# A change to a kernel

A Trainium2 kernel in Tile. Each change is traced through the code before it is run; then its result is given, and at the end why.

## The inputs

From the reference program:

~~~python
kernel_name = 'mk_conv_seq_d2_conv_nhwc512_17ea09'
~~~

The reference program's inputs, by name, type and shape:

~~~text
x: float32 [8, 32, 32, 512]
L0_conv_gn_scale: float32 [512]
L0_conv_gn_bias: float32 [512]
L0_conv_w_qkv: float32 [512, 1536]
L0_conv_b_qkv: float32 [1536]
L0_conv_w_out: float32 [512, 512]
L0_conv_b_out: float32 [512]
L1_conv_ln_g: float32 [512]
L1_conv_ln_b: float32 [512]
L1_conv_wq: float32 [512, 512]
L1_conv_bq: float32 [512]
L1_conv_wv: float32 [512, 512]
L1_conv_bv: float32 [512]
L1_conv_dw_w: float32 [512, 1, 7, 7]
L1_conv_dw_b: float32 [512]
L1_conv_pw_w: float32 [2, 512, 1, 1]
L1_conv_mq_w: float32 [512, 512]
L1_conv_mq_b: float32 [512]
L1_conv_mk_w: float32 [512, 512]
L1_conv_mk_b: float32 [512]
L1_conv_mv_w: float32 [512, 512]
L1_conv_mv_b: float32 [512]
L1_conv_mo_w: float32 [512, 512]
L1_conv_mo_b: float32 [512]
L1_conv_mlp_w: float32 [512, 512]
L1_conv_mlp_b: float32 [512]
~~~

## The kernel

This version passes the check below. Parts that the changes do not touch are left out, as marked.

~~~python
from contextlib import ExitStack
import concourse.bass as bass
import concourse.tile as tile
from concourse import mybir
from concourse.bass import ds, ts
from concourse.masks import make_identity
from concourse._compat import with_exitstack
F32 = mybir.dt.float32
I32 = mybir.dt.int32
AF = mybir.ActivationFunctionType
ALU = mybir.AluOpType
AX = mybir.AxisListType
PSUM = bass.MemoryType.PSUM
DRAM = bass.MemoryType.DRAM
P = 128
B = 8
H = W = 32
S = H * W
C = 512
NC = C // P
NT = S // P
QB = 512
NQB = S // QB
NQT = QB // P
NH = 8
HD = 64
NHP = NH // 2
GRP = 16
G = 16
NS = G * G
KS = 7
SQ = 32
NSQ = P // SQ
# ... lines 34 to 37 left out
class InOrder:
    class Engine:
        def __init__(self, tc, engine):
            self.tc, self.engine = tc, engine
        def __getattr__(self, name):
            op = getattr(self.engine, name)
# ... lines 44 to 52 left out
class Attention:
# ... lines 54 to 56 left out
    def __init__(self, nc, ident, ps_mm, ps_sc, ps_av, work, dram, n_inv):
        self.n_inv = n_inv
        self.nc, self.ident, self.work, self.dram = nc, ident, work, dram
# ... lines 60 to 64 left out
    def scores(self, u):
        nc, n = self.nc, u["tiles"]
        nk = 2 * QB // n
        if u["at"] == 0:
            self.sums = self.work.tile([P, 2, NQT], F32, tag="sums", name="sums", bufs=3)
        u["sums"] = self.sums
        sc = [self.ps_sc.tile([P, 2 * QB], F32, tag="sc", name="sc") for _ in range(2)]
        for i in range(n):
            for k0 in range(0, nk, QB):
                w = min(QB, nk)
                for m in range(2):
                    for h in range(2):
                        rows = ds(h * HD, HD)
                        nc.tensor.matmul(
                            sc[h][ds(m * HD, HD), ds(i * nk + k0, w)],
                            lhsT=u["q"][rows, ds(i * P + m * HD, HD)],
                            rhs=u["k"][rows, ds(k0, w)],
# ... lines 82 to 90 left out
        for h in range(2):
            e = self.work.tile([P, 2 * QB], F32, tag="e", name="e", bufs=2)
            for i in range(n):
                nc.scalar.activation(
                    e[:, ts(i, nk)], sc[h][:, ts(i, nk)], AF.Exp, bias=nmax[h][:, i : i + 1],
# ... lines 96 to 99 left out
    def moved(self, u, h):
        nc, shape = self.nc, [P, NSQ, NS // P, NQT, SQ]
# ... lines 102 to 106 left out
        there = u["there", h] = self.dram.tile(
            [P, NSQ, NS // P * QB // NSQ], F32, tag="sq_d", name="sq_d", bufs=4
        )
        nc.sync.dma_start(there, sq.rearrange("p s j i q -> p s (j i q)"))
    def taken(self, u, h):
        there, shape = u["there", h], [P, NSQ, NS // P, NQT, SQ]
        u["et", h] = self.work.tile(shape, F32, tag="et", name="et", bufs=2)
        self.nc.sync.dma_start(
            u["et", h].rearrange("p r j i q -> p r (j i q)"),
            there.rearrange("(r k) s x -> (k s) r x", r=NSQ),
        )
    def product(self, u):
        self.av = self.ps_av.tile([P, QB], F32, tag="av", name="av")
        av = self.av.rearrange("p (i r q) -> p r i q", i=NQT, q=SQ)
        nkt = NS // P
        for j in range(nkt):
            for h in range(2):
                self.nc.tensor.matmul(
                    av[ds(h * HD, HD)],
# ... lines 126 to 130 left out
    def share(self, sums):
# ... lines 132 to 137 left out
        self.share_d = self.dram.tile([P, SQ], F32, tag="rs_d", name="rs_d", bufs=3)
        nc.sync.dma_start(self.share_d, turned)
    def spread(self):
        inv = self.work.tile([P, NSQ, NQT, SQ], F32, tag="inv", name="inv", bufs=self.n_inv)
        there = self.share_d.rearrange("(r c) q -> r (c q)", r=NSQ)
        for h in range(2):
            self.nc.sync.dma_start(
                inv[ds(h * HD, HD)].rearrange("p r i q -> p r (i q)"),
                there[:, ts(h, NQT * SQ)].partition_broadcast(HD),
            )
        return inv
# ... lines 149 to 151 left out
class MovedAttention(Attention):
# ... lines 153 to 166 left out
    def moved(self):
        et = self.work.tile([P, 2, NSQ, NT, 2, SQ], F32, tag="et", name="et")
        for s in range(NSQ):
            for r in range(NSQ):
                self.nc.sync.dma_start(
                    et[ds(s, SQ, NSQ), :, r].rearrange("p h j n q -> p h (j n q)"),
                    self.sq[ts(r, SQ), :, s].rearrange("p h j n q -> p h (j n q)"),
                )
        return et
    def part(self, et, v, hp, half, first):
        if half == 0 and first:
            self.av = self.ps_av.tile([P, QB], F32, tag="av", name="av")
        av = self.av[:, ts(half, 2 * P)].rearrange("p (n r q) -> p r n q", n=2, q=SQ)
        for j in range(0 if first else NQT, NQT if first else NT):
            for h in range(2):
                self.nc.tensor.matmul(
                    av[ds(h * HD, HD)],
                    lhsT=v[j // 2][:, j % 2, ds(hp % 2 * P + h * HD, HD)],
# ... lines 185 to 189 left out
def attention_then_deformable_attention(
# ... lines 191 to 197 left out
    w_out: bass.AP,
# ... lines 199 to 201 left out
    wq: bass.AP,
# ... lines 203 to 219 left out
):
# ... lines 221 to 223 left out
    const = ctx.enter_context(tc.tile_pool(name="const", bufs=1))
    dram = ctx.enter_context(tc.tile_pool(name="dram", bufs=1, space=DRAM))
# ... lines 226 to 228 left out
    ident = const.tile([P, P], F32, tag="ident", name="ident")
    make_identity(nc, ident)
    minus_half = const.tile([P, NC], F32, tag="minus_half", name="minus_half")
    nc.gpsimd.memset(minus_half, -0.5)
    mid = [dram.tile([S, C], F32, tag=f"mid{b}", name=f"mid{b}") for b in range(B)]
    hat_d = [dram.tile([P, NT, C], F32, tag=f"hat{b}", name=f"hat_d{b}") for b in range(B)]
    def mm_tile():
        return ps_mm.tile([P, QB], F32, tag="mm", name="mm")
    def by_chunk(w):
        return w.rearrange("(c p) o -> p c o", p=P)
    def load_w(pool, w, name):
        t = pool.tile([P, NC, w.shape[1]], F32, tag=name, name=name)
        nc.sync.dma_start(t, by_chunk(w))
        return t
    def load_cols(pool, v, name):
        t = pool.tile([P, v.shape[0] // P], F32, tag=name, name=name)
        with nc.allow_non_contiguous_dma(reason="a vector onto partitions"):
            nc.sync.dma_start(t, v.rearrange("(c p) -> p c", p=P))
        return t
    def load_row(pool, v, name):
        t = pool.tile([P, C], F32, tag=name, name=name)
        nc.sync.dma_start(t, v.partition_broadcast(P))
# ... lines 251 to 287 stand in the diff
    def project(lhsT, rhs):
        ps = mm_tile()
        out = ps[:, 0 : rhs(0).shape[-1]]
        for c in range(NC):
            for m in range(2):
                half = ds(m * HD, HD)
                nc.tensor.matmul(
                    out[half], lhsT=lhsT(c)[:, half], rhs=rhs(c), start=(c == 0), stop=(c == NC - 1)
                )
        return out
    due = []
    def at(place, step):
        due.append((place, len(due), step))
# ... lines 301 to 305 left out
    o_d = [dram.tile([P, NC, NS], F32, tag=f"o{b}", name=f"o_d{b}") for b in range(B)]
    def conv_pad(pad, ps, bq_row, half):
        nc.vector.tensor_tensor(
            pad[:, ds(3 + half * (H // 2), H // 2), ds(3, W)],
            ps.rearrange("p (i j) -> p i j", j=W),
            bq_row.rearrange("p (i j) -> p i j", j=W),
            ALU.add,
        )
    def conv_tap(acc, pad, dww, cb, i, first, part=None):
        u, v = divmod(i, KS)
        tap = dww[:, cb, i : i + 1]
        src = pad[:, ds(u, G, 2), ds(v, G, 2)]
        acc = acc.rearrange("p (i j) -> p i j", j=G)
        if part is not None:
            to = acc if first else part.rearrange("p (i j) -> p i j", j=G)
            nc.scalar.activation(to, src, AF.Copy, scale=tap)
            if not first:
                nc.gpsimd.tensor_tensor(acc, to, acc, ALU.add)
        elif first:
            nc.vector.tensor_scalar(acc, src, tap, None, ALU.mult)
        else:
            nc.vector.scalar_tensor_tensor(acc, src, tap, acc, ALU.mult, ALU.add)
    keep = ctx.enter_context(tc.tile_pool(name="keep", bufs=1))
    fold = {}
    def kept(name):
        return keep.tile([P, NC, C], F32, tag=name, name=name)
    bqq, bvk, bvv, bv_c, bq_c, dwb = (
        keep.tile([P, NC], F32, tag=n, name=n)
        for n in ("bqq", "bvk", "bvv", "bv_c", "bq_c", "dwb")
    )
    pww = keep.tile([P, NC, 2], F32, tag="pww", name="pww")
# ... lines 337 to 339 left out
    def load_biases():
        with nc.allow_non_contiguous_dma(reason="small vectors onto partitions"):
            for t, v in (
                (bvk, mk_b), (bv_c, bv), (bvv, mv_b), (bqq, mq_b), (bq_c, bq), (dwb, dw_b),
            ):
                nc.gpsimd.dma_start(t, v.rearrange("(c p) -> p c", p=P))
            for o in range(2):
                nc.gpsimd.dma_start(
                    pww[:, :, o], pw_w[o].rearrange("(c p) a b -> p (c a b)", p=P)
# ... lines 349 to 351 left out
    def set_refs():
# ... lines 353 to 356 left out
        nc.vector.tensor_scalar(refs[:, 1, 0:1], refs[:, 1, 0:1], float(P // G), None, ALU.add)
        nc.vector.tensor_scalar(refs, refs, 0.5, 2.0 / G, ALU.add, ALU.mult)
        nc.vector.tensor_scalar(refs, refs, -1.0, None, ALU.add)
    def corners(th):
# ... lines 361 to 364 left out
        vt.tensor_tensor(co, th, refs.rearrange("p h o -> p (h o)"), ALU.add)
        vt.tensor_scalar(co, co, 1.0, G / 2.0, ALU.add, ALU.mult)
        vt.tensor_scalar(co, co, 1.0, 0.5 * (W - 1), ALU.add, ALU.mult)
# ... lines 368 to 375 left out
        vt.tensor_scalar(c2[:, 1, :], c2[:, 0, :], 1.0, None, ALU.add)
        w2 = keep.tile([P, 2, 4], F32, tag="w2", name="w2")
        vt.tensor_tensor(w2[:, 1, :], co, c2[:, 0, :], ALU.subtract)
        vt.tensor_scalar(w2[:, 0, :], w2[:, 1, :], -1.0, 1.0, ALU.mult, ALU.add)
# ... lines 380 to 387 left out
        fi = keep.tile([P, 4, 2], F32, tag="fi", name="fi")
        for k in range(4):
            ax, ay = k % 2, k // 2
            vt.tensor_tensor(wt[:, k, :], w4[:, ax, :, 1], w4[:, ay, :, 0], ALU.mult)
            vt.scalar_tensor_tensor(
                fi[:, k, :], cl4[:, ay, :, 0], float(W), cl4[:, ax, :, 1], ALU.mult, ALU.add
            )
        ii = keep.tile([P, 4, 2], I32, tag="ii", name="ii")
        vt.tensor_copy(ii, fi)
        return ii, wt
# ... lines 398 to 412 stand in the diff
    with ExitStack() as l0:
        wp = l0.enter_context(tc.tile_pool(name="w0", bufs=1))
        work = l0.enter_context(tc.tile_pool(name="work0", bufs=2))
        nc = InOrder(tc)
        NX = 2
        NX_T = 3
        xs = {}
        def load_x(b, t):
            if b < B:
                xs[b, t] = work.tile([P, C], F32, tag="x", name="x", bufs=NX)
                nc.gpsimd.dma_start(xs[b, t], x_tok[b][ts(t, P), :])
        x2 = work.tile([P, NC, QB], F32, tag="xT", name="x2", bufs=NX_T)
        for t in range(NQT):
            xs[0, t] = work.tile([P, C], F32, tag="attT", name="x0", bufs=NQB * NHP)
            nc.gpsimd.dma_start(xs[0, t], x_tok[0][ts(t, P), :])
            xs[0, NQT + t] = x2[:, t, :]
            nc.sync.dma_start(xs[0, NQT + t], x_tok[0][ts(NQT + t, P), :])
        w3 = [kept(name) for name in ("wA", "wB", "wC")]
        gsc = load_cols(wp, gn_scale, "gsc")
        gbi = load_cols(wp, gn_bias, "gbi")
        bqkv = load_cols(wp, b_qkv, "bqkv")
        for i in (1, 0, 2):
            nc.sync.dma_start(w3[i], by_chunk(w_qkv)[:, :, ts(i, C)])
        bout = load_row(wp, b_out, "bout")
        room_w = {}
        def load_weight(w):
            room_w["w"] = work.tile([P, NC, C], F32, tag="w", name="w", bufs=1)
            nc.gpsimd.dma_start(room_w["w"], by_chunk(w))
        lng_row = load_row(wp, ln_g, "lng_row")
        lnb_row = load_row(wp, ln_b, "lnb_row")
        gmat = wp.tile([P, P], F32, tag="gmat", name="gmat")
        nc.gpsimd.memset(gmat, 1.0 / GRP)
        g3 = gmat.rearrange("p (g c) -> p g c", c=GRP)
        ng = P // GRP
        nc.gpsimd.affine_select(
            out=g3, in_=g3, pattern=[[-GRP, ng], [0, GRP]], compare_op=ALU.is_ge,
            fill=0.0, base=0, channel_multiplier=1,
        )
        nc.gpsimd.affine_select(
            out=g3, in_=g3, pattern=[[GRP, ng], [0, GRP]], compare_op=ALU.is_ge,
            fill=0.0, base=GRP - 1, channel_multiplier=-1,
        )
        att = MovedAttention(nc, ident, ps_mm, ps_sc, ps_av, work, dram, 1)
        xTs, qkv, vals = {}, {}, {}
        def norm_steps(b, start, places):
            room = {}
            def turn(t):
# ... lines 460 to 464 left out
                ps = mm_tile()
                for c in range(NC):
                    nc.tensor.transpose(ps[:, ts(c, P)], xs[b, t][:, ts(c, P)], ident)
                nc.scalar.copy(xTs[b, blk][:, :, ts(i, P)], ps.rearrange("p (c q) -> p c q", q=P))
# ... lines 469 to 472 left out
            def two_tiles(i):
                blk, half = divmod(i, NQT // 2)
                for c in range(NC):
                    nc.vector.bn_stats(
                        room["stats"][:, c, i, :], xTs[b, blk][:, c, ts(half, 2 * P)]
# ... lines 478 to 483 left out
            def means():
                mv = room["mv"]
                ps = mm_tile()
                for m in range(2):
                    half = ds(m * HD, HD)
                    nc.tensor.matmul(
                        ps[half, 0:NC], lhsT=gmat[:, half], rhs=mv[:, :, 0], start=True, stop=True
                    )
                mu = room["mu"] = work.tile([P, NC], F32, tag="mu", name="mu")
                nc.vector.tensor_copy(mu, ps[:, 0:NC])
                dev = room["dev"] = work.tile([P, NC], F32, tag="dev", name="dev")
                nc.vector.tensor_tensor(dev, mv[:, :, 0], mu, ALU.subtract)
                nc.vector.tensor_tensor(dev, dev, dev, ALU.mult)
                nc.vector.tensor_tensor(dev, dev, mv[:, :, 1], ALU.add)
            def deviations():
                ps = mm_tile()
                for m in range(2):
                    half = ds(m * HD, HD)
                    nc.tensor.matmul(
                        ps[half, 0:NC], lhsT=gmat[:, half], rhs=room["dev"], start=True, stop=True
# ... lines 504 to 506 left out
            def factors():
                nc.vector.tensor_tensor(room["rs"], room["rs"], gsc, ALU.mult)
                room["add"] = work.tile([P, NC], F32, tag="nadd", name="nadd")
                nc.vector.tensor_tensor(room["add"], room["mu"], room["rs"], ALU.mult)
                nc.vector.tensor_tensor(room["add"], gbi, room["add"], ALU.subtract)
            def norm(blk):
                xT, add, rs = xTs[b, blk], room["add"], room["rs"]
                for c in range(NC):
                    if b == 0:
                        nc.vector.tensor_scalar(
                            xT[:, c, :], xT[:, c, :], rs[:, c : c + 1], add[:, c : c + 1],
                            ALU.mult, ALU.add,
                        )
                    else:
                        nc.scalar.activation(
                            xT[:, c, :], xT[:, c, :], AF.Identity,
                            bias=add[:, c : c + 1], scale=rs[:, c : c + 1],
# ... lines 524 to 532 left out
        def qkv_steps(b, hp, places):
            room = qkv[b, hp] = {}
            def rows(name, w0, bias, blk):
                if name == "q":
                    out = room[name, blk] = work.tile([P, QB], F32, tag=name, name=name, bufs=3)
                elif blk == 0:
                    room[name] = work.tile([P, S], F32, tag=name, name=name)
                xT = xTs[b, blk]
                ps = project(lambda c: w3[w0 // C][:, c, ds(w0 % C, P)], lambda c: xT[:, c, :])
                if name == "k":
                    out = room[name].rearrange("p (s j q) -> p s j q", s=NSQ, q=SQ)
                    out, ps = out[:, :, ts(blk, NQT), :], att.by_blocks(ps)
                scale = 1.0 if name == "k" else 1.0 / HD
                nc.scalar.activation(out, ps, AF.Identity, bias=bias, scale=scale)
            kb, qb = bqkv[:, NC + hp : NC + hp + 1], bqkv[:, hp : hp + 1]
            steps = [
                step
                for blk in range(NQB)
                for step in (
                    lambda blk=blk: rows("k", C + hp * P, kb, blk),
                    lambda blk=blk: rows("q", hp * P, qb, blk),
# ... lines 554 to 557 left out
        def value_steps(b, pp, places):
            mine = vals[b, pp] = []
            def values(i):
# ... lines 561 to 563 left out
                ps = mm_tile()
                for t in range(2):
                    for c in range(NC):
                        for m in range(2):
                            nc.tensor.matmul(
                                ps[ds(m * HD, HD), ts(t, 2 * P)],
                                lhsT=xT[:, c, ds((2 * i + t) % NQT * P + m * HD, HD)],
                                rhs=w3[2][:, c, ds(pp * 2 * P, 2 * P)],
                                start=(c == 0), stop=(c == NC - 1),
                            )
                nc.scalar.copy(v, ps.rearrange("p (t o) -> p t o", t=2))
            for i, place in enumerate(places):
                at(place, lambda i=i: values(i))
        def out_steps(b, attT, places, last=False):
            src = x_tok[b].rearrange("(t p) c -> p t c", p=P)
            dst = mid[b].rearrange("(t p) c -> p t c", p=P)
            room = {}
            to_mid, to_hat = [nc.gpsimd if last else nc.sync] * 2
            by = nc.vector if last else nc.gpsimd
            def row(name, t):
                if last and name == "hat":
                    tag, bufs = ("q", 3) if t < NQT else ("v", 5)
                    return work.tile([P, C], F32, tag=tag, name=name, bufs=bufs)
                if last and t >= NQT + NX:
                    return (conv["bq"], conv["part"].rearrange("p a s -> p (a s)"))[t % 2]
                if last and t >= NQT:
                    return work.tile([P, C], F32, tag="x", name=name, bufs=NX)
                return work.tile([P, C], F32, tag="xr", name=name, bufs=4)
            def fetch(t):
                room[t] = row("xr", t)
                nc.gpsimd.dma_start(room[t], src[:, t, :])
            def add(t):
                nc.gpsimd.tensor_tensor(room[t], room[t], bout, ALU.add)
            def out(t):
                room["ps", t] = project(
                    lambda c: attT[c, t // NQT][:, ts(t % NQT, P)], lambda c: room_w["w"][:, c, :]
                )
            def summed(t):
                xr = room[t]
                nc.vector.tensor_tensor(xr, room["ps", t], xr, ALU.add)
                to_mid.dma_start(dst[:, t, :], xr)
                stats = work.tile([P, 6], F32, tag="stats1", name="stats1", bufs=2)
                mv = room["mv", t] = work.tile([P, 3], F32, tag="mv1", name="mv1", bufs=4)
                nc.vector.bn_stats(stats, xr)
                nc.vector.bn_aggr(mv[:, 0:2], stats)
                rstd(mv[:, 2:3], mv[:, 1:2], 1e-5)
            def norm(t):
                xr, mv = room[t], room["mv", t]
                hat = row("hat", t)
                nc.vector.tensor_scalar(
                    hat, xr, mv[:, 0:1], mv[:, 2:3], ALU.subtract, ALU.mult
                )
                by.tensor_tensor(hat, hat, lng_row, ALU.mult)
                by.tensor_tensor(hat, hat, lnb_row, ALU.add)
                (nc.scalar if last and t >= NQT else to_hat).dma_start(hat_d[b][:, t, :], hat)
            for t in range(NT):
                for place, what in zip(places[t], (fetch, add, out, summed, norm)):
                    at(place, lambda t=t, what=what: what(t))
        def attention_out(attT, hp, qt, n, et, sums, values):
            blk, t = divmod(qt, NQT)
            half = t // 2
            for first in (True, False):
                at(n + 1.02 - first, lambda first=first: att.part(et, values, hp, half, first))
            if half == 0:
# ... lines 628 to 633 left out
            at(n - 1.1, lambda: share.update(inv=att.spread()))
# ... lines 635 to 640 left out
        conv, head = {}, {}
        def fold_steps(first):
            raws, wT = {}, {}
            rows = {}
            def row(name, dst, raw, vec):
                rows[name] = ByRow(dst, raws[raw], vec)
            def spare():
                return work.tile([P, NC, QB], F32, tag="xT", name="raw", bufs=NX_T)
            def fetch(name, w):
                raws[name] = spare()
                nc.gpsimd.dma_start(raws[name], by_chunk(w))
            def turn(name, m):
                if name == "v" and m == 0:
                    wT[name] = spare()
                src = room_w["w"] if name == "v" else raws["wq"]
                ps = mm_tile()
                for c in range(NC):
                    nc.tensor.transpose(ps[:, ts(c, P)], src[:, c, ts(m, P)], ident)
                nc.scalar.copy(wT[name][:, m, :], ps)
            def product(dst, tag, name, raw, i):
                if i == 0:
                    fold[dst] = kept(tag)
                ps = project(lambda m: wT[name][:, m, ts(i, P)], lambda m: raws[raw][:, m, :])
                nc.scalar.copy(fold[dst][:, i, :], ps)
            at(first + 18.3, number)
            at(first + 18.35, load_biases)
            at(first + 19.3, set_refs)
            at(first + 17.7, lambda: load_weight(wv))
# ... lines 669 to 700 stand in the diff
                head["o"] = work.tile([P, S], F32, tag="k", name="o0").rearrange("p (c s) -> p c s", c=NC)
                nc.gpsimd.dma_start(head["o"], o_d[0][:, :, :])
            def gelus():
                for cb in range(NC):
                    o = head["o"][:, cb, :]
# ... lines 706 to 718 stand in the diff
            at(last + 2.4, where)
        def conv_prep():
            conv["bq"] = wp.tile([P, C], F32, tag="bq_x", name="bq_x")
            nc.gpsimd.dma_start(conv["bq"], bq.partition_broadcast(P))
            conv["dww"] = wp.tile([P, NC, KS * KS], F32, tag="dww_x", name="dww_x")
            nc.gpsimd.dma_start(conv["dww"], dw_w.rearrange("(c p) a u v -> p c (a u v)", p=P))
            conv["pad"] = wp.tile([P, PADH, PADW], F32, tag="pad_x", name="pad_x")
            nc.gpsimd.memset(conv["pad"], 0.0)
            conv["part"] = wp.tile([P, 2, NS], F32, tag="part_x", name="part_x")
        def conv_chunk(b, cb, n):
            room = {}
            def operand():
                room["hat"] = work.tile([P, NT, P], F32, tag="hat_x", name="hat_x", bufs=1)
                nc.sync.dma_start(room["hat"], hat_d[b][:, :, ts(cb, P)])
            def fill(par):
                room["ps", par] = project(
                    lambda c: room["hat"][:, par * NC + c, :], lambda c: room_w["w"][:, c, :]
# ... lines 736 to 738 left out
            def tap(i, name, part):
                first = name not in room
                if first:
                    room[name] = work.tile([P, NS], F32, tag=name, name=name, bufs=1)
                conv_tap(
                    room[name], conv["pad"], conv["dww"], cb, i, first,
                    conv["part"][:, i % 2, :] if part else None,
                )
            def joined():
                nc.gpsimd.tensor_tensor(room["od"], room["od"], room["oa"], ALU.add)
                nc.gpsimd.dma_start(o_d[b][:, cb, :], room["od"])
            loaded, starts, counts, end = conv_plan[cb]
# ... lines 751 to 755 left out
            for unit, by_scalar, by_vector in counts:
                early = by_scalar if unit == end else by_scalar // 2
                for k in range(by_scalar):
                    place = 0.05 + 0.01 * k if k < early else 0.9 + 0.01 * k
                    at(n + unit + place, lambda i=i: tap(i, "oa", True))
# ... lines 761 to 778 left out
        per = NHP * NT
# ... lines 780 to 789 left out
            (21.3, 22.3, 23.3, 26.3),
        ]
        first_values = (1.3, 2.3, 3.3, 4.3)
        value_places = [(-1.7, 2.3, 3.6, 4.3), (10.3, 18.3, 19.3, 20.3)]
        norm_places = [
            *(8.4, 8.45, 16.4, 16.45, 22.4, 22.45, 23.4, 23.45),
            *(9.85, 17.86, 22.86, 23.95),
            *(23.97, 24.03, 25.03, 25.81, 25.85, 26.85),
        ]
        out_places = [3.3, 5.3, 6.3, 7.3, 11.3, 13.3, 14.3, 15.3]
# ... lines 800 to 806 stand in the diff
        run_due(0)
        attT = {}
        for b in range(B):
            first = b * per
            for hp in range(1, NHP):
                places = first_places if b == 0 else pair_places
                qkv_steps(b, hp, [first + p for p in places[hp]])
            value_steps(b, 1, [first + p for p in value_places[1]])
            if b + 1 < B:
                norm_steps(b + 1, first, norm_places)
                qkv_steps(b + 1, 0, [first + per + p for p in pair_places[0]])
                value_steps(b + 1, 0, [first + per + p for p in value_places[0]])
            if b > 0:
                chunks = [(b - 2, cb) for cb in range(2, NC)] + [(b - 1, cb) for cb in range(2)]
                if b == 1:
                    at(first + 15.6, lambda: load_weight(wq))
                else:
                    for place, w in ((0.95, w_out), (7.6, wq), (9.95, w_out), (15.6, wq)):
                        at(first + place, lambda w=w: load_weight(w))
                for i, cb in chunks:
                    if 0 <= i < EARLY:
                        conv_chunk(i, cb, first - per * (b - 1 - i))
# ... lines 829 to 831 left out
            for hp in range(NHP):
                for qt in range(NT):
                    n = first + hp * NT + qt
                    if n % per == 0 and b > 0:
                        last, attT = attT, {}
                        out_steps(
                            b - 1, last,
# ... lines 839 to 842 left out
                    et = att.push(
# ... lines 844 to 847 left out
                        q=t["q", qt // NQT][:, ts(qt % NQT, P)],
# ... lines 849 to 852 left out
        out_steps(B - 1, attT, [last_places(B * per, t) for t in range(NT)], last=True)
        run_due(B * per + 100)
    with ExitStack() as l1:
        nc = tc.nc
        def pool(name, bufs=1):
            return l1.enter_context(tc.tile_pool(name=name, bufs=bufs, reuse_waits="tile"))
        late, late2, cv, cvhat, first, raw, wp = (
            pool(n) for n in ("late", "late2", "cv", "cvhat", "first", "raw", "w2")
        )
        work = pool("work1", 2)
        nc = InOrder(tc)
        wvk, wvv, wqq = fold["wvk"], fold["wvv"], fold["wqq"]
        lng, lnb = (wp.tile([P, NC], F32, tag=n, name=n) for n in ("lng", "lnb"))
        dww = cv.tile([P, NC, KS * KS], F32, tag="dww", name="dww")
        def load_small():
            with nc.allow_non_contiguous_dma(reason="small vectors onto partitions"):
                for t, v in ((lng, ln_g), (lnb, ln_b)):
                    nc.sync.dma_start(t, v.rearrange("(c p) -> p c", p=P))
        def load_conv():
            nc.sync.dma_start(dww, dw_w.rearrange("(c p) a u v -> p c (a u v)", p=P))
        pads = [cv.tile([P, PADH, PADW], F32, tag=f"pad{i}", name=f"pad{i}") for i in range(PADS)]
        parts = cv.tile([P, 2, NS], F32, tag="parts", name="parts")
        att = Attention(nc, ident, ps_mm, ps_sc, ps_av, work, dram, 2)
        smps = {}
        def prep():
# ... lines 878 to 884 stand in the diff
                sample(0, h)
            for pad in pads:
                nc.gpsimd.memset(pad, 0.0)
            load_late()
            query_step(0, 0)
            query_step(0, 1)
            for hp in range(NHP):
                key_step(0, hp)
            for t in range(2):
                value_step(0, t)
        chat, room = {}, {}
        def conv_fetch(b, cb):
            chat[b, cb] = cvhat.tile([P, NT, P], F32, tag="hat", name="hat", bufs=2)
            nc.sync.dma_start(chat[b, cb], hat_d[b][:, :, ts(cb, P)])
        def conv_load(b):
            room[b, "o"] = cv.tile([P, NC, NS], F32, tag="o", name="o")
            nc.sync.dma_start(room[b, "o"], o_d[b][:, :, :])
        def fill(b, cb, par):
            hat = chat[b, cb]
# ... lines 904 to 906 left out
        def tap(b, cb, i, lane):
            if i == 0:
                room["chunk", lane] = cv.tile([P, NS], F32, tag="chunk", name="chunk", bufs=PADS)
            chunk = room["chunk", lane]
            part = parts[:, i % 2, :] if lane else None
            conv_tap(chunk, pads[lane], dww, cb, i, i == 0, part)
            if i == KS * KS - 1:
                nc.gpsimd.dma_start(o_d[b][:, cb, :], chunk)
        def conv_gelu(b):
            o = room[b, "o"]
            for cb in range(NC):
# ... lines 918 to 925 stand in the diff
            room[b, "ii"], room[b, "wt"] = corners(room["th"])
        def gather(b, h):
            for k in range(4):
                row = room["row", k] = cv.tile([P, C], F32, tag="row", name="row", bufs=4)
                nc.gpsimd.indirect_dma_start(
                    out=row,
                    out_offset=None,
                    in_=mid[b][:, :],
                    in_offset=bass.IndirectOffsetOnAxis(ap=room[b, "ii"][:, k, h : h + 1], axis=0),
                )
        def sample(b, h):
            if h == 0:
                smps[b] = cv.tile([P, 2, C], F32, tag="smp", name="smp")
            s = smps[b][:, h, :]
            for k in range(4):
                row, weight = room["row", k], room[b, "wt"][:, k, h : h + 1]
                if k == 0:
                    nc.vector.tensor_scalar(s, row, weight, None, ALU.mult)
                else:
                    nc.vector.scalar_tensor_tensor(s, row, weight, s, ALU.mult, ALU.add)
        hat, keys, vals, queries, attH = {}, {}, {}, {}, {}
        def fetch_hat(hi):
            hat[hi] = raw.tile([P, NC, C], F32, tag="hat", name="hat_h", bufs=2)
            nc.sync.dma_start(hat[hi], hat_d[hi // 2][:, ts(hi % 2, NC), :])
        def sampled(b, c, s0, n):
            return smps[b][:, c % 2, ds(2 * s0 + c // 2, n, 2)]
        def key_step(b, hp):
            if hp == 0:
                keys[b] = late.tile([P, NHP, NS], F32, tag="keys", name="keys", bufs=2)
            ps = project(lambda c: wvk[:, c, ts(hp, P)], lambda c: sampled(b, c, 0, NS))
            nc.scalar.activation(
                keys[b][:, hp, :].rearrange("p (s j q) -> p s j q", s=NSQ, q=SQ),
                att.by_blocks(ps), AF.Identity, bias=bvk[:, hp : hp + 1],
            )
        def value_step(b, t):
            if t == 0:
                vals[b] = late2.tile([P, 2, C], F32, tag="vals", name="vals", bufs=2)
            ps = project(lambda c: sampled(b, c, t * P, P), lambda c: wvv[:, c, :])
            nc.scalar.copy(vals[b][:, t, :], ps)
        def query_step(hi, hp):
            q = queries[hi, hp] = work.tile([P, QB], F32, tag="q", name="q")
            ps = project(lambda c: wqq[:, c, ts(hp, P)], lambda c: hat[hi][:, c, :])
            nc.scalar.activation(q, ps, AF.Identity, bias=bqq[:, hp : hp + 1])
        def tmp(name, bufs):
            return work.tile([P, C], F32, tag=name, name=name, bufs=bufs)
        def back_steps(hi, start, step, tail=False):
            b, half = divmod(hi, 2)
            xs = mid[b].rearrange("(t p e) c -> e t p c", e=2, p=P)[half]
            outs = out_tok[b].rearrange("(t p e) c -> e t p c", e=2, p=P)[half]
            xr, z, zn, zT, res = {}, {}, {}, {}, {}
            n_units = 2 * B * NHP
            def fetch(t):
                xr[t] = tmp("xr", 4)
                nc.sync.dma_start(xr[t], xs[t])
            def add(t):
                nc.gpsimd.tensor_tensor(xr[t], xr[t], bo_row, ALU.add)
            def joined(t):
                ps = project(lambda c: attH[hi][:, c, ts(t, P)], lambda c: wo[:, c, :])
                z[t] = tmp("z", 4)
                nc.vector.tensor_tensor(z[t], ps, xr[t], ALU.add)
                stats = work.tile([P, 6], F32, tag="stats", name="stats")
                mv = xr["mv", t] = work.tile([P, 3], F32, tag="mv", name="mv")
# ... lines 988 to 990 left out
            def norm(t):
                zn[t], mv = tmp("zn", 2), xr["mv", t]
# ... lines 993 to 995 left out
            def turned(t):
                ps = mm_tile()
                for c in range(NC):
                    nc.tensor.transpose(ps[:, ts(c, P)], zn[t][:, ts(c, P)], ident)
                zT[t] = tmp("zT", 2)
                for half in range(2):
                    nc.scalar.copy(zT[t][:, ts(half, C // 2)], ps[:, ts(half, C // 2)])
            def mlp(t):
                res["ps", t] = project(lambda c: zT[t][:, ts(c, P)], lambda c: wm[:, c, :])
            def biased(t):
                res[t] = tmp("res", 3)
                nc.vector.tensor_tensor(res[t], res["ps", t], bm_row, ALU.add)
            def gelu(t):
                nc.scalar.activation(res[t], res[t], AF.Gelu)
            def end(t):
                (nc.vector if tail else nc.gpsimd).tensor_tensor(res[t], res[t], z[t], ALU.add)
                (nc.sync if tail else nc.gpsimd).dma_start(outs[t], res[t])
            for t in range(NC):
# ... lines 1014 to 1022 left out
                steps = (fetch, add), (joined, norm), (turned, mlp, biased)
# ... lines 1024 to 1032 left out
        def unit_steps(n):
            hi, hp = divmod(n, NHP)
            b = hi // 2
            u = dict(tiles=NQT, at=0, v=lambda j, h: vals[b][:, j, ds((2 * hp + h) * HD, HD)])
# ... lines 1037 to 1048 left out
            at(n + 0.041, lambda: att.taken(u, 1))
            at(n + 0.0411, lambda: u.update(inv=att.spread()))
            last = n + 1 == 2 * B * NHP
            at(n + (1.3 if last else 1.1), lambda: att.product(u))
            at(n + (1.305 if last else 1.2), scale)
            if not last and n:
                at(n + 0.042, lambda: query_step(*divmod(n + 1, NHP)))
        def conv_steps():
            for lane, chunks in enumerate(((0, 3, 6), (1, 2, 4, 5, 7))):
                free = 0.5 + lane
# ... lines 1059 to 1065 stand in the diff
                        at(place + 0.02, lambda lane=lane, par=par: fill_end(lane, par))
                    unit = int(fills[1]) + 1
                    i = 0
                    while i < KS * KS:
                        points = unit % (2 * NHP) in (NHP - 1, NHP, NHP + 2)
                        count = 7 if lane else 3 if points else 5
                        for j in range(count):
                            if i == KS * KS:
                                break
                            place = 0.25 + 0.01 * j if not lane else 0.045 + 0.001 * j if j < 4 else 0.65 + 0.01 * j
                            at(unit + place, lambda b=b, cb=cb, i=i, lane=lane: tap(b, cb, i, lane))
# ... lines 1077 to 1079 left out
        def point_steps(b):
            last = 2 * NHP * b - NHP
            ready = last - (b == 1)
# ... lines 1083 to 1087 left out
            for h, (p0, p1) in enumerate(((-0.28, 0.0415), (1.72, 2.0415))):
                place = last if h else ready
# ... lines 1090 to 1093 left out
                at(first + place, lambda hp=hp: key_step(b, hp))
            for t, place in enumerate((-0.81, 0.18)):
                at(first + place, lambda t=t: value_step(b, t))
        def load_late():
            nonlocal bq_row, wo, wm, bo_row, bm_row, wq_r
            wo = load_w(late2, mo_w, "wo")
            wm = load_w(late2, mlp_w, "wm")
            bo_row = load_row(late, mo_b, "bo_row")
            bm_row = load_row(late2, mlp_b, "bm_row")
            bq_row = load_row(wp, bq, "bq_row")
# ... lines 1104 to 1120 stand in the diff
        conv_steps()
        for b in range(1, B):
            point_steps(b)
        for hi in range(2 * B):
            if hi > 1:
                at(NHP * (hi - 1) - (1.5 if hi == 2 else 1), lambda hi=hi: fetch_hat(hi))
            if hi + 1 < 2 * B:
                back_steps(hi, NHP * (hi + 1) + 1, 1)
            else:
                back_steps(hi, NHP * (hi + 1) + 0.65, 0.1, tail=True)
# ... lines 1131 to 1138 left out
_OUTS = [((B, H, W, C), "float32")]
# ... lines 1140 to 1158 left out
~~~

## The check

Each version is built for the chip and then run in the instruction-level simulator with its race detector on. The run must end, and the outputs must be finite and agree with the reference within bounds. A version can fail by a data race, a semaphore race, a deadlock, NaN or inf, wrong values, a read of memory that it has not written, or a refusal by the build. The simulator fills memory that was never written with NaN and refuses most reads of bytes that still belong to an earlier tile. Tile gives a tile its slot at its first write; tiles of one tag take their slots in the order in which the code first writes them, while other ready work may be reordered; a deadlock over slots is found when the kernel is built.

## Change 1, to the kernel above

~~~diff
--- before.py
+++ after.py
@@ -251,37 +251,28 @@
         return t
     class ByRow:
         def __init__(self, dst, w, vec):
-            ps = mm_tile()
+            self.dst, self.ps = dst, mm_tile()
             for c in range(NC):
-                nc.tensor.matmul(
-                    ps[0:1], lhsT=vec[:, c : c + 1], rhs=w[:, c, :],
-                    start=(c == 0), stop=(c == NC - 1),
-                )
-            self.dst, self.ps = dst, ps
-        def away(self, pool, queue):
-            row = pool.tile([P, C], F32, tag="v", name="row_b", bufs=5)[0:1]
-            nc.scalar.copy(row, self.ps[0:1])
-            self.there = dram.tile([1, C], F32, tag="row_b", name="row_b", bufs=3)
-            queue.dma_start(self.there, row)
-        def back(self, pool, queue):
-            self.col = pool.tile([P, NC], F32, tag="mu", name="col", bufs=2)
+                for h in range(2):
+                    nc.tensor.matmul(
+                        self.ps[ds(h * HD, 1), ts(h, C // 2)],
+                        lhsT=vec[:, c : c + 1], rhs=w[:, c, ts(h, C // 2)],
+                        start=(c == 0), stop=(c == NC - 1),
+                    )
+        def away(self, row, queue):
+            for h in range(2):
+                nc.scalar.copy(row[ds(h * HD, 1), 0 : C // 2], self.ps[ds(h * HD, 1), ts(h, C // 2)])
+            self.there = dram.tile([2, C // 2], F32, tag="row_b", name="row_b", bufs=3)
+            queue.dma_start(self.there, row[ds(0, 2, HD), 0 : C // 2])
+        def back(self, col, queue):
+            self.got = col
             with nc.allow_non_contiguous_dma(reason="a vector onto partitions"):
-                queue.dma_start(self.col, self.there.rearrange("a (c p) -> p (a c)", p=P))
-        def add(self):
-            nc.vector.tensor_tensor(self.dst, self.col, self.dst, ALU.add)
-    def repeat(pool, vec, bufs):
-        rep = pool.tile([P, C], F32, tag="xr", name="rep_w", bufs=bufs).rearrange("p (c q) -> p c q", q=P)
-        nc.vector.tensor_copy(rep, vec.unsqueeze(2).to_broadcast([P, NC, P]))
-        return rep
-    def add_row(pool, dst, w, vec, bufs):
-        add_repeated(dst, w, repeat(pool, vec, bufs))
-    def add_repeated(dst, w, rep):
-        ps = mm_tile()
-        for c in range(NC):
-            nc.tensor.matmul(
-                ps, lhsT=rep[:, c, :], rhs=w[:, c, :], start=(c == 0), stop=(c == NC - 1)
-            )
-        nc.vector.tensor_tensor(dst, ps, dst, ALU.add)
+                queue.dma_start(col, self.there.rearrange("a (c p) -> p (a c)", p=P))
+        def spread(self, rows, queue):
+            self.got = rows
+            queue.dma_start(rows, self.there.rearrange("a c -> (a c)").partition_broadcast(P))
+        def add(self, engine):
+            engine.tensor_tensor(self.dst, self.got, self.dst, ALU.add)
     def rstd(dst, var, eps):
         nc.vector.tensor_scalar(dst, var, eps, None, ALU.add)
         nc.gpsimd.tensor_tensor(dst, dst, minus_half[:, 0 : dst.shape[1]], ALU.pow)
@@ -398,15 +389,21 @@
     def offsets_product(o):
         ps = mm_tile()
         for cb in range(NC):
-            nc.tensor.matmul(
-                ps[0:2, 0:NS], lhsT=pww[:, cb, :], rhs=o[:, cb, :],
-                start=(cb == 0), stop=(cb == NC - 1),
-            )
+            for h in range(2):
+                nc.tensor.matmul(
+                    ps[ds(h * HD, 2), 0:P], lhsT=pww[:, cb, :], rhs=o[:, cb, ts(h, P)],
+                    start=(cb == 0), stop=(cb == NC - 1),
+                )
         return ps
+    def bounded(th, ps):
+        for h in range(2):
+            nc.scalar.activation(th[ds(h * HD, 2), :], ps[ds(h * HD, 2), 0:P], AF.Tanh)
+        return th
     def turn_offsets(th):
         ps = mm_tile()[:, 0:4]
         for h in range(2):
-            nc.tensor.transpose(ps[:, ts(h, 2)], th[:, ts(h, P)], ident[0:2, 0:2])
+            rows = ds(h * HD, 2)
+            nc.tensor.transpose(ps[:, ts(h, 2)], th[rows, :], ident[rows, rows])
         th4 = keep.tile([P, 4], F32, tag="th4", name="th4")
         nc.scalar.copy(th4, ps)
         return th4
@@ -669,32 +666,36 @@
             at(first + 19.3, lambda: fetch("mk", mk_w))
             for m in range(NC):
                 at(first + 23.5 + m // 2 + 0.05 * (m % 2), lambda m=m: turn("v", m))
-            at(first + 28.7, lambda: load_weight(w_out))
+            at(first + 28.3, lambda: load_weight(w_out))
             at(first + 26.7, lambda: fetch("mv", mv_w))
             for i, place in enumerate((25.5, 27.5, 28.5, 29.5)):
                 at(first + place, lambda i=i: product("wvk", "wC", "v", "mk", i))
-            at(first + 29.55, lambda: row("k", bvk, "mk", bv_c))
-            at(first + 29.56, lambda: rows["k"].away(work, nc.gpsimd))
-            at(first + 31.9, lambda: rows["k"].back(work, nc.gpsimd))
+            def row_tile():
+                return work.tile([P, C], F32, tag="v", name="row_b", bufs=5)
+            def col_tile():
+                return work.tile([P, NC], F32, tag="mu", name="col", bufs=2)
+            at(first + 24.65, lambda: row("k", bvk, "mk", bv_c))
+            at(first + 24.651, lambda: rows["k"].away(row_tile(), nc.gpsimd))
+            at(first + 27.9, lambda: rows["k"].back(col_tile(), nc.gpsimd))
             at(first + 32.55, lambda: fetch("wq", wq))
             for i, place in enumerate((30.5, 31.5, 32.5, 32.52)):
                 at(first + place, lambda i=i: product("wvv", "wB", "v", "mv", i))
             last = first + per
             at(last + 0.6, lambda: wT.update(q=spare()))
-            at(last + 2.41, lambda: rows["k"].add())
+            at(last + 2.41, lambda: rows["k"].add(nc.vector))
             at(last + 3.5, lambda: row("v", bvv, "mv", bv_c))
-            at(last + 3.51, lambda: rows["v"].away(work, nc.scalar))
-            at(last + 4.28, lambda: rows["v"].back(work, nc.scalar))
+            at(last + 3.51, lambda: rows["v"].away(row_tile(), nc.scalar))
+            at(last + 4.28, lambda: rows["v"].back(col_tile(), nc.scalar))
             at(last + 3.6, lambda: fetch("mq", mq_w))
             for m in range(NC):
                 at(last + 4.27 + 0.001 * m, lambda m=m: turn("q", m))
             for i in range(NC):
                 at(last + 4.5 + 0.01 * i, lambda i=i: product("wqq", "wA", "q", "mq", i))
             at(last + 4.48, lambda: row("q", bqq, "mq", bq_c))
-            at(last + 4.481, lambda: rows["q"].away(work, nc.scalar))
-            at(last + 4.515, lambda: rows["q"].back(work, nc.scalar))
+            at(last + 4.481, lambda: rows["q"].away(row_tile(), nc.scalar))
+            at(last + 4.515, lambda: rows["q"].back(col_tile(), nc.scalar))
             for name in ("v", "q"):
-                at(last + 4.9, lambda name=name: rows[name].add())
+                at(last + 4.9, lambda name=name: rows[name].add(nc.vector))
         def head_steps(first):
             last = first + per
             def load():
@@ -706,13 +707,12 @@
                     nc.scalar.activation(o, o, AF.Gelu, bias=dwb[:, cb : cb + 1])
             def shifts():
                 ps = offsets_product(head["o"])
-                head["th"] = work.tile([P, NS], F32, tag="oa", name="th", bufs=1)[0:2]
-                nc.scalar.activation(head["th"], ps[0:2, 0:NS], AF.Tanh)
+                head["th"] = bounded(work.tile([P, NS], F32, tag="oa", name="th", bufs=1)[:, 0:P], ps)
             def turned():
                 head["th4"] = turn_offsets(head["th"])
             def where():
                 head["ii"], head["wt"] = corners(head["th4"])
-            at(first + 24.9, load)
+            at(first + 29.3, load)
             at(last + 0.51, gelus)
             at(last + 1.23, shifts)
             at(last + 2.01, turned)
@@ -800,7 +800,13 @@
         norm_steps(0, -100, norm_places)
         at(-72.5, lambda: load_weight(w_out))
         at(-73, lambda: nc.vector.tensor_scalar(bqkv[:, 0:NC], bqkv[:, 0:NC], 1.0 / HD, None, ALU.mult))
-        at(5.4, lambda: add_row(work, bout, room_w["w"], bqkv[:, 2 * NC : 3 * NC], 4))
+        def row_x():
+            return work.tile([P, C], F32, tag="xr", name="row_b", bufs=4)
+        out_row = {}
+        at(5.4, lambda: out_row.update(b=ByRow(bout, room_w["w"], bqkv[:, 2 * NC : 3 * NC])))
+        at(5.41, lambda: out_row["b"].away(row_x(), nc.gpsimd))
+        at(6.9, lambda: out_row["b"].spread(row_x(), nc.gpsimd))
+        at(7.9, lambda: out_row["b"].add(nc.gpsimd))
         qkv_steps(0, 0, first_places[0])
         value_steps(0, 0, first_values)
         at(3.5, conv_prep)
@@ -878,7 +884,6 @@
             fetch_hat(0)
             load_small()
             fetch_hat(1)
-            reps.extend(repeated(vec) for vec in (bvv, lnb))
             room[0, "ii"], room[0, "wt"] = head["ii"], head["wt"]
             for h in range(2):
                 gather(0, h)
@@ -918,8 +923,7 @@
                 nc.scalar.activation(o[:, cb, :], o[:, cb, :], AF.Gelu, bias=dwb[:, cb : cb + 1])
         def offsets(b):
             ps = offsets_product(room[b, "o"])
-            room["tanh"] = cv.tile([2, NS], F32, tag="th", name="th")
-            nc.scalar.activation(room["tanh"], ps[0:2, 0:NS], AF.Tanh)
+            room["tanh"] = bounded(cv.tile([P, P], F32, tag="th", name="th"), ps)
         def offsets_turned(b):
             room["th"] = turn_offsets(room["tanh"])
         def targets(b):
@@ -1059,7 +1063,11 @@
                 for k in chunks:
                     b, cb = EARLY + k // NC, k % NC
                     first = next(n for n in range(60) if n + 0.49 > free)
-                    fills = [first + (0.49 if first > 1 else 0.05), first + 0.55]
+                    fills = [first + 0.49, first + 0.55]
+                    if first == 1:
+                        fills = [first + 0.05, first + 0.055]
+                    if first == 2:
+                        fills = [first + 0.49, first + 1.49]
                     at(fills[0] - 1.8, lambda b=b, cb=cb: conv_fetch(b, cb))
                     for par, place in enumerate(fills):
                         at(place, lambda b=b, cb=cb, par=par: fill(b, cb, par))
@@ -1104,17 +1112,24 @@
             load_conv()
             wq_r = load_w(first, wq, "wq_r")
         def rows():
-            add_repeated(bo_row, wo, reps[0])
-            add_repeated(bm_row, wm, reps[1])
-        def repeated(vec):
-            return repeat(work, vec, 4)
+            late_rows.extend(ByRow(row, w, vec) for row, w, vec in ((bo_row, wo, bvv), (bm_row, wm, lnb)))
+            for row in late_rows:
+                row.away(tmp("xr", 4), nc.gpsimd)
+        def rows_spread():
+            for row in late_rows:
+                row.spread(tmp("xr", 4), nc.gpsimd)
+        def rows_added():
+            for row in late_rows:
+                row.add(nc.gpsimd)
         def scaled():
             for c in range(NC):
                 nc.vector.tensor_scalar(wm[:, c, :], wm[:, c, :], lng[:, c : c + 1], None, ALU.mult)
         bq_row = wo = wm = bo_row = bm_row = wq_r = None
-        reps = []
+        late_rows = []
         prep()
         at(0.2, rows)
+        at(1.2, rows_spread)
+        at(2.2, rows_added)
         at(0.21, scaled)
         for n in range(2 * B * NHP):
             unit_steps(n)
~~~

### Trace

1. Hunks in order.
- `ByRow`: each vector-by-matrix product is split into two halves, at partitions 0 and 64 of one `mm` tile. `away`, `back`, `spread` and `add` now take their tiles or engine; `repeat` and `add_repeated` are removed; DRAM tag `row_b` becomes [2, 256].
- `offsets_product`, `bounded`, `turn_offsets`: the offsets sit at partitions 0:2 and 64:66, in 128 columns.
- `fold_steps`: the "k" row moves from 29.55 to 24.65, `back` from 31.9 to 27.9, the `w_out` load from 28.7 to 28.3.
- `head_steps`: `th` is a [P, 128] view of tag "oa"; `load` moves from 24.9 to 29.3.
- Setup: `bout` goes through DRAM at 5.4, 5.41, 6.9 and 7.9, with tag "xr".
- Second phase: `reps` is removed, `th` is [P, P], two fill times change, and the row adds go to 0.2, 1.2 and 2.2.

2. `ByRow.__init__`. For h=0 the output is `ps[0:1, 0:256]`, for h=1 `ps[64:65, 256:512]`; lhsT is [128, 1] and rhs is [128, 256]. The output starts 0 and 64 are legal column tiles. Does the interleaved `start=(c == 0)` of h=1 clear h=0's bits? The Trainium skill's PSUM page says that a first matmul clears the bank only on the 32-partition quadrants it writes. Quadrants 0 and 2 differ, so each sum survives c=1 to 3. Both contract over all 128 rows, so they share a row tile and differ only by column tile, which may share a bank.

3. `away`. ScalarE copies ps partition 0, columns 0:256, and partition 64, columns 256:512, into `row[...,0:256]`. `row[ds(0, 2, HD), 0 : C // 2]` names partitions 0 and 64, exactly the bytes written. The partition step is in dim 0, which a DMA permits. `there` is filled wholly, as [2, 256].

4. `back`: "a (c p) -> p (a c)" with p=128 gives a=0..1 and c=0..1; column 2a+c holds element 256a+128c+p, which is the channel order of `bvk`. Column 3, p=127 is element 511. `spread` flattens to 512 elements and broadcasts to [P, 512]. Both agree with their destinations.

5. `add(nc.gpsimd)` for `bout`, `bo_row`, `bm_row`: `rows` and `dst` are SBUF tiles, so no PSUM reaches GpSimd. `bout` is first consumed by `out_steps` of batch 0, scheduled from unit 32; 7.9 precedes it. At 5.4, `room_w["w"]` is `w_out` from -72.5, and the next printed load is at 32+15.6.

6. The "k" row at 24.65. `mk` is fetched at 19.3 and `load_biases` runs at 18.35, both earlier in trace order. Tag "v" has 5 slots. The last batch's pair-1 values hold four; pair 0's four end with hp=1, near unit 19, so a fifth slot is free. "mu" has 2 slots, and `norm_steps` does not run for a batch after the last. `col` from 27.9 lives to 34.41 unhindered. No cycle follows.

7. `w_out` at 28.3: the single "w" slot holds `wv`, whose last `turn` is at 23.5+1+0.05 = 24.55, so it is released. Later head load: "k" slots only free up further by 29.3, and `gelus` is at 32.51 relative to `first`.

8. DRAM `row_b`: out, k, v, q, bo, bm. The late rows also take two "xr" tiles at 0.2 and two at 1.2, against 4 slots; the first pair is read out by its own DMA. `rows` at 0.2 reads unscaled `wm` before `scaled` at 0.21, as intended. The first places of `back_steps` are left out.

9. Fills: lane 0 begins with free=0.5, first=1, at 1.05 and 1.055, ending 1.07 and 1.075. Lane 1 has free=1.5, first=2, at 2.49 and 3.49, and taps start at unit int(3.49)+1 = 4. No tap runs before its pad is full.

10. `offsets_product`: `ps[0:2, 0:128]` takes `o[:, cb, 0:128]` and `ps[64:66, 0:128]` takes columns 128:256. Quadrants 0 and 2 again, K=128, so flags and row tiles are sound. `bounded` writes `th[0:2]` and `th[64:66]`, the exact bytes read later; lane starts match.

11. `turn_offsets`. For h=0 the transpose takes `th[0:2, :]` with `ident[0:2, 0:2]` to `ps[:, 0:2]`. For h=1 it takes `th[64:66, :]` with `ident[64:66, 64:66]` to `ps[:, 2:4]`. The identity block is right, the shapes are [128, 2], and the values would be right in isolation. Question: may these two run at once? The operands start at partitions 0 and 64 with K=2, so they occupy row groups 0 and 2 of the array. The Trainium skill's tensor-engine page says that matmuls in distinct row groups run concurrently, about 4 ns apart.

12. Where do they write? `ps = mm_tile()[:, 0:4]` is one tile, one bank. Both outputs cover partitions 0:128, hence all four quadrants. The PSUM page of the Trainium skill states that different row tiles may not access one bank at the same time, that software must order them, and that two such writes to one bank × quadrant collide, silently wrong at 1 or 2 columns. Here each writes 2 columns. Disjoint columns do not help, since the bank × quadrant counts.

13. Does anything order them? Between them the loop holds only `rows = ds(h * HD, 2)`; no other engine touches `ps` until `nc.scalar.copy(th4, ps)`. Two TensorE instructions get queue order only, which is insufficient across row tiles. Before the change both read `th` at partitions 0:2, in one row tile, so queue order sufficed. `scores` also uses row tiles 0 and 64, but writes `sc[0]` and `sc[1]`, separate tiles. The lines inside `InOrder` are left out; its name suggests trace order, and no printed line shows a completion wait between neighbours on TensorE.

14. The path is reached: `turned` at last+2.01 calls it for batch 0's head, and `offsets_turned` calls it for later batches.

15. Forecast: row arithmetic, slot reuse and operand legality close as far as printed. The fault met first is the pair of transposes from row tiles 0 and 64 into one PSUM bank with nothing ordering them; it stands on every schedule that issues them back to back. A PSUM bank conflict between two TensorE writes is expected.

Verdict before the run: it fails with a data race (chance of passing: 17 in 100).

### Result

The version failed with a data race.

~~~text
PsumBankConflict: PSUM bank conflict (core 0): PE WRITE(mm_18263) and the earlier PE WRITE(mm_18263) both use PSUM bank 1, partitions 0-31, and nothing orders them: the earlier instruction is PE instruction #7385 and engine PE is only synchronized with PE instructions through #7376. PSUM collision: two Tensor Engine matmuls from different row tiles (stationary operands at SBUF partitions 0 and 64, tiling mode 32x128) write the same PSUM bank quadrant (partitions 0-127 and 0-127) without ordering. The PE array runs different row tiles of one tiling mode concurrently; on trn2 this is NRT error 1004 (PSUM_COLLISION) at 4 or more fp32 columns per matmul and silently wrong sums at 1-2 columns.
Prior Instruction I-18264 :  PE Matmult wait:S[Activation_49]>=1721 out=[dt.float32@mm_18263_set:[[512, 128], [1, 2]]] in=[dt.float32@ident_69_set:[[128, 2], [1, 2]], dt.float32@th_18243_set:[[256, 2], [1, 128]]] start_tensor_calc=True stop_tensor_calc=True is_transpose=True tile_size=(32, 128) tile_position=(0, 0)  update:S[PE_49]++1
Current Instruction I-18265 :  PE Matmult wait:S[Activation_49]>=1722 out=[dt.float32@mm_18263_set+2:[[512, 128], [1, 2]]] in=[dt.float32@ident_69_set+8256:[[128, 2], [1, 2]], dt.float32@th_18243_set+16384:[[256, 2], [1, 128]]] start_tensor_calc=True stop_tensor_calc=True is_transpose=True tile_size=(32, 128) tile_position=(64, 0)  update:S[PE_49]++1
~~~

## Trying a fix

Steps 11 to 13 found this fault. The message's instructions I-18264 and I-18265 are the two transposes of `turn_offsets`, at tile positions (0, 0) and (64, 0); both write `mm_18263` in bank 1, and #7385 is ordered only behind #7376. Each row tile needs its own PSUM tile.

~~~diff
--- before.py
+++ after.py
@@ -401,10 +401,10 @@
         return th
     def turn_offsets(th):
-        ps = mm_tile()[:, 0:4]
+        th4 = keep.tile([P, 4], F32, tag="th4", name="th4")
         for h in range(2):
             rows = ds(h * HD, 2)
-            nc.tensor.transpose(ps[:, ts(h, 2)], th[rows, :], ident[rows, rows])
-        th4 = keep.tile([P, 4], F32, tag="th4", name="th4")
-        nc.scalar.copy(th4, ps)
+            ps = mm_tile()[:, 0:2]
+            nc.tensor.transpose(ps, th[rows, :], ident[rows, rows])
+            nc.scalar.copy(th4[:, ts(h, 2)], ps)
         return th4
     with ExitStack() as l0:
~~~

Two live tiles never share a bank, and if the second transpose takes the slot of the first, it waits for the copy that ends the first tile. Each tile is copied out before the next is requested, so one `mm` slot at a time suffices and no slot cycle should arise. `th4` receives columns 0:2 and 2:4 as before. The risk left is a fault in the moved rows or fills that the first one hid. Chance of passing: 85 in 100.

The patched version gave wrong values.

~~~text
output 0 (8, 32, 32, 512): relative error 3.368e-02 (under 2e-2 is asked for); farthest at (6, 4, 12, 378): 2.6311159133911133 for 2.0753531455993652
~~~

### A second try, on top of the first

The bank conflict is gone; a fault that it hid now shows, in the values. The farthest element lies in batch 6, the first whose convolution the second phase computes in `conv_steps` (likely, as `EARLY` is left out). For lane 0's first chunk the change sets `fills = [first + 0.05, first + 0.055]`, and each `fill_end` follows 0.02 later: fills at 1.05 and 1.055, ends at 1.07 and 1.075. Both fills precede both ends, whereas 0.05 with 0.55, or 0.49 with 0.55, kept fill and end paired. The lines that store the fill's PSUM result are left out; likely they keep one entry, so the second fill replaces the first and both halves of the pad get par 1. The repair here is to end par 0 before par 1 is filled. Lane 1's 2.49 and 3.49 already do.

~~~diff
--- before.py
+++ after.py
@@ -1066,5 +1066,5 @@
                     fills = [first + 0.49, first + 0.55]
                     if first == 1:
-                        fills = [first + 0.05, first + 0.055]
+                        fills = [first + 0.05, first + 0.075]
                     if first == 2:
                         fills = [first + 0.49, first + 1.49]
~~~

The order becomes fill 1.05, end 1.07, fill 1.075, end 1.095, so each half of the pad takes its own product, and both still stand in unit 1. Taps still begin in unit 2, since int(1.075) + 1 is 2. At most one fill result is held at a time, which needs no more `mm` slots than before. The main risk is that the left-out store keys by `par`, in which case the wrong values have another source. Chance of passing: 77 in 100.

The patched version passed the check.

The run confirms that the move from 1.055 to 1.075 brings the values within bounds; how the fill result is kept, which the try guessed from left-out lines, it does not show. The patch cures the fault and gives up only 0.02 of the move: the second fill stands at 1.075, where change 1 had 1.055 and the kernel before it had 1.55. The first cause says "#7385 is ordered only behind #7376"; in fact #7385 is the earlier write, and PE is synchronized only through #7376. It also says "needs its own PSUM tile"; a wait between the two writes would also do. The patched version was not run on a chip.

## Why change 1 failed

The PSUM page that step 12 names decides the race: TensorE writes from different row tiles may not use one bank quadrant at the same time, and software must order them. Before the change both transposes read `th` from partition 0, so they shared a row tile and queue order sufficed.

The second fault lies in `conv_steps`. A result that is held from one scheduled step to a later one must be consumed before the next step replaces it. The old spacing of 0.06 or more between two fills exceeded the 0.02 that each `fill_end` trails; the change cut the first chunk's spacing to 0.005. Tile orders accesses to tiles but cannot tell that a step was handed the wrong one. That the two fills share one entry is likely, since the storing lines are left out.

On a chip the unordered transposes would put the result at risk: at two columns per matmul the page and the message give silently wrong sums. No chip run is shown.

The trace in hindsight. The forecast was right about the first failure. Steps 11 to 13 decided it, and they hold. Step 13 leaned on the left-out body of `InOrder`, saying that its name "suggests trace order"; the message settles that it places no sufficient wait there.

The second fault was missed. Step 9 printed the ends 1.07 and 1.075 beside the fills 1.05 and 1.055, but asked only whether the taps begin after the pad is full, not whether the first end still precedes the second fill. Step 15's statement that the rest closes "as far as printed" therefore left a value fault open. Step 6 rested on left-out lines for the value tiles, and step 8 left the first `back_steps` places open; the pass of the patched version shows no fault at either.

To carry over. When a change moves small matmul or transpose operands to another 32-partition group, check whether neighbouring TensorE instructions from different row tiles of one tiling mode still write one PSUM bank quadrant; disjoint columns and queue order do not make that safe. When a change moves scheduled steps closer together, list the new order of every producer and its consumer, and check that no held result is replaced before it is used.
